# A change to a kernel

A Trainium2 kernel in raw Bass. Each change is traced through the code before it is run; then its result is given, and at the end why.

## The kernel

This version passes the check below. Parts that the changes do not touch are left out, as marked.

~~~python
from contextlib import ExitStack
import concourse.bass as bass
from concourse import mybir
F32 = mybir.dt.float32
F32R = mybir.dt.float32r
ALU = mybir.AluOpType
ACT = mybir.ActivationFunctionType
AX = mybir.AxisListType.X
P = 128
def wait(eng, sem, value):
    if not (isinstance(value, int) and value <= 0):
        eng.wait_ge(sem, value)
class Chain:
    def __init__(self, eng, sem):
        self.eng, self.sem, self.base, self.n = eng, sem, 0, 0
    def step(self, ins):
        ins.then_inc(self.sem, 1)
        self.n += 1
        self.eng.wait_ge(self.sem, self.base + self.n)
    def enter(self, i, per_round):
        self.first, self.per_round = self.n, per_round
        self.base = (i - 1) * per_round
    def leave(self, rounds):
        assert self.n == self.first + self.per_round, (self.n - self.first, self.per_round)
        self.base, self.n = 0, self.first + rounds * self.per_round
def xattn_moe_kernel(nc, x, ctx, Wq, bq, Wk, bk, Wv, bv, nw, router_w, sw1, sb1, sw2, sb2,
                     ew1, eb1, ew2, eb2, out):
    B, LQ, D = x.shape
    NK, KD = ctx.shape[1:]
    E, _, H = ew1.shape
    T = B * LQ
    NT = T // P
    HB = H // P
    KT = NK // P
    TAIL = NK - KT * P
    TAILE = TAIL + TAIL % 2
    NKT = KT + 1
# ... lines 38 to 47 stand in the diff
    NG = len(GROUPS)
    def tile_rows(j):
# ... lines 50 to 56 stand in the diff
        def sem(name):
            return st.enter_context(nc.semaphore(name))
# ... lines 59 to 69 stand in the diff
        ph1 = ExitStack()
        craw = [sb(f"craw{u}", [P, NKT, KD], F32, ph1) for u in range(2)]
        cnat = sb("cnat", [P, NKT, 2 * KD], F32R, ph1)
        cT = [sb(f"cT{u}", [P, KT * P + TAILE], F32R, ph1) for u in range(2)]
        probs = [sb(f"probs{s}", [P, NK + NK % 2], F32, ph1) for s in range(2)]
# ... lines 75 to 80 stand in the diff
        qh = [sb(f"qh{u}", [P, LQ], F32R, ph1) for u in range(2)]
        ql = [sb(f"ql{u}", [P, LQ], F32R, ph1) for u in range(2)]
        oT = sb("oT", [KD, LQ], F32, ph1)
        st6 = sb("st6", [P, NT, 6], F32, ph1)
# ... lines 85 to 97 left out
        rows = sb("rows", [NCOL, P], F32, ph1)
# ... lines 99 to 103 left out
        wqT = sb("wqT", [P, D], F32, ph1)
        wk2T = sb("wk2T", [P, 2 * KD + 1], F32, ph1)
        wqk = sb("wqk", [P, 2 * KD + 1], F32, ph1)
        rwT = sb("rwT", [P, E], F32, ph1)
# ... lines 108 to 132 stand in the diff
        PV = ps[0:KD, 6, 0:LQ]
        MI = ps[:, 7, :]
        x_in0, x_in1, setup_in = sem("x_in0"), sem("x_in1"), sem("setup_in")
        ctx_in = [sem("ctx_in0"), sem("ctx_in1")]
        cpv_in = [sem("cpv_in0"), sem("cpv_in1")]
        w_in = [sem("w_in0"), sem("w_in1")]
        consts = sem("consts")
        setT, setT_out = sem("setT"), sem("setT_out")
        setM, setM_out = sem("setM"), sem("setM_out")
        c_hi, w_hi = sem("c_hi"), sem("w_hi")
        c_split = sem("c_split")
        w_split = sem("w_split")
        pool_chain, dve_chain = sem("pool_chain"), sem("dve_chain")
        stats1, stats2_out = sem("stats1"), sem("stats2_out")
        ln1, ln2 = sem("ln1"), sem("ln2")
        cT_full, cT_out = sem("cT_full"), sem("cT_out")
        xnT_full, xnT_out = sem("xnT_full"), sem("xnT_out")
        q_full, qh_out, q_out = sem("q_full"), sem("qh_out"), sem("q_out")
        s_done = sem("s_done")
        bias_done = sem("bias_done")
        exp_done = sem("exp_done")
        pt_full = sem("pt_full")
        pt0_out, pt1_out = sem("pt0_out"), sem("pt1_out")
        pv_done, oT_out = sem("pv_done"), sem("oT_out")
        o_done, x1_out = sem("o_done"), sem("x1_out")
# ... lines 158 to 171 stand in the diff
            def load_keys(dst, b, done):
                nc.sync.dma_start(dst[:, 0:KT, :], ctx[b, 0:KT * P, :].rearrange("(p j) d -> p j d", j=KT)).then_inc(done, 16)
                nc.sync.dma_start(dst[0:TAIL, KT, :], ctx[b, KT * P:NK, :]).then_inc(done, 16)
            def load_weights(w1, w2, u):
                nc.sync.dma_start(wraw[u][:, 0:H], w1).then_inc(w_in[u], 16)
                nc.sync.dma_start(wraw[u][:, H:2 * H].rearrange("p (j o) -> p j o", j=HB),
                                  w2.rearrange("(j p) o -> p j o", p=P)).then_inc(w_in[u], 16)
# ... lines 179 to 193 stand in the diff
            load_weights(sw1, sw2, 0)
# ... lines 195 to 204 stand in the diff
                if not (isinstance(b, int) and (b == 0 or b == B - 1)):
                    wait(sp, pv_done, b)
# ... lines 207 to 209 left out
            with sp.Fori(1, PAIRS - 1) as i:
                batch(2 * i, 0, False)
# ... lines 212 to 233 stand in the diff
            gp.affine_select(out=ident[:], in_=ident[:], compare_op=ALU.not_equal, fill=1.0, base=0,
                             pattern=[[-1, P]], channel_multiplier=1).then_inc(consts, 1)
            gp.memset(eps1[:], 1e-5)
            gp.memset(eps2[:], 1e-8)
            ch.step(gp.memset(mhalf[:], -0.5))
            def split_ctx(b, k):
                pool.wait_ge(c_hi, b + 1)
                gp.tensor_tensor(cnat[:, :, KD:2 * KD], craw[k][:], cnat[:, :, 0:KD].bitcast(F32),
                                 ALU.subtract).then_inc(c_split, 1)
            def split_weights(n, e, u):
                pool.wait_ge(w_hi, n + 1)
                gp.tensor_tensor(Wl[:, e, :], wraw[u][:], Wh[:, e, :].bitcast(F32), ALU.subtract).then_inc(w_split, 1)
            def norm1(b):
                wait(pool, xnT_full, b)
                t = bass.ts(b, 2)
                ch.step(gp.tensor_tensor(xn[:], xa[:, t, :], mv1[:, t, 0:1].broadcast_to([P, 2, D]), ALU.subtract))
                gp.tensor_tensor(xn[:], xn[:], rstd1[:, 1, t].unsqueeze(2).broadcast_to([P, 2, D]),
                                 ALU.mult).then_inc(ln1, 1)
                gp.tensor_tensor(xa[:, t, :], xa[:, t, :],
                                 bvB[:].unsqueeze(1).broadcast_to([P, 2, D]), ALU.add).then_inc(xb_out, 1)
# ... lines 254 to 259 stand in the diff
                ch.step(gp.tensor_tensor(lnt[:, 3, :], lnt[:, 2, :], mhalf[:, 0:2], ALU.pow))
                ch.step(gp.tensor_tensor(lnt[:, 4, :], mv2[:, :, 1], lnt[:, 3, :], ALU.mult))
                ch.step(gp.tensor_tensor(lnt[:, 5, :], lnt[:, 4, :], lnt[:, 3, :], ALU.mult))
                ch.step(gp.tensor_tensor(lnt[:, 6, :], lnt[:, 5, :], eps2[:], ALU.add))
                ch.step(gp.tensor_tensor(lnt[:, 7, :], lnt[:, 6, :], mhalf[:, 0:2], ALU.pow))
                ch.step(gp.tensor_tensor(lnt[:, 0, :], lnt[:, 7, :], lnt[:, 3, :], ALU.mult))
                gp.tensor_tensor(yn[:], yn[:], lnt[:, 0, :].unsqueeze(2).broadcast_to([P, 2, D]),
                                 ALU.mult).then_inc(ln2, 1)
            split_ctx(0, 0)
# ... lines 269 to 275 stand in the diff
            def cycle(b, k):
                if not (isinstance(b, int) and b >= B - 2):
                    norm1(b + 2)
                if not (isinstance(b, int) and b < 2):
                    norm2(b - 2)
                split_weights(b, E if isinstance(b, int) and b == 0 else b - 1, k)
                if not (isinstance(b, int) and b >= B - 2):
                    split_ctx(b + 2, k)
            cycle(0, 0)
            cycle(1, 1)
            with pool.Fori(1, PAIRS - 1) as i:
                ch.enter(i, 2 * (1 + 7))
                cycle(2 * i, 0)
                cycle(2 * i + 1, 1)
            ch.leave(PAIRS - 2)
            cycle(B - 2, 0)
            cycle(B - 1, 1)
# ... lines 293 to 318 stand in the diff
            act.wait_ge(setT, 4)
            a.copy(wqT[:], ps[:, 0, 0:D]).then_inc(setT_out, 1)
            a.copy(cols[:], ps[:, 2, 0:NCOL]).then_inc(setT_out, 1)
            a.copy(rwT[:], ps[:, 3, 0:E]).then_inc(setT_out, 1)
            act.wait_ge(setM, 3)
            a.copy(wqk[:], ps[:, 0, 0:2 * KD + 1]).then_inc(setM_out, 1)
            def ctx_groups(b, k, gs):
                for g in gs:
# ... lines 327 to 329 left out
                    a.copy(cT[k][:, j0 * P:j0 * P + w], PT[g % 2][:, 0:w]).then_inc(cT_out, 1)
            def queriesT(b):
                act.wait_ge(xnT_full, b + 1)
                a.copy(xnT[:], MI[:, 0:LQ]).then_inc(xnT_out, 1)
            def queries(b, k):
                act.wait_ge(q_full, b + 1)
                a.activation(qh[k][:], MI[:, 0:LQ], ACT.Identity, bias=bqk[:, 0:1]).then_inc(qh_out, 1)
            def ctx_hi(b, k):
                wait(act, ctx_in[k], (b + (2 - k)) * 16)
                wait(act, cT_full, NG * b)
                a.copy(cnat[:, :, 0:KD], craw[k][:]).then_inc(c_hi, 1)
            def weights_hi(n, e, u):
                wait(act, w_in[u], (n + (2 - u)) * 16)
                a.copy(Wh[:, e, :], wraw[u][:]).then_inc(w_hi, 1)
# ... lines 344 to 371 left out
            def cycle(b, k):
                first = isinstance(b, int) and b == 0
                last = isinstance(b, int) and b == B - 1
                more = not (isinstance(b, int) and b >= B - 2)
                if not last:
                    ctx_groups(b + 1, 1 - k, (0, 1))
                exps(2 * b + 1, k, 1)
                if more:
                    queriesT(b + 2)
                if not last:
                    ctx_groups(b + 1, 1 - k, (2, 3))
                weights_hi(b, E if first else b - 1, k)
                if more:
                    queries(b + 2, k)
                prob_groups(b, k, (0, 1))
                if not last:
                    exps(2 * b + 2, 1 - k, 0)
                if more:
                    ctx_hi(b + 2, k)
                prob_groups(b, k, (2, 3))
                if not first:
                    attn_out(b - 1)
                if not (isinstance(b, int) and b < 2):
                    normedT(b - 2)
            cycle(0, 0)
            cycle(1, 1)
            with act.Fori(1, PAIRS - 1) as i:
                cycle(2 * i, 0)
                cycle(2 * i + 1, 1)
            cycle(B - 2, 0)
            cycle(B - 1, 1)
            weights_hi(B, B - 1, 0)
# ... lines 404 to 410 stand in the diff
                wait(act, split_out, n - 1)
                a.activation(rl[n % 2][:], ps[:, j, :], ACT.Relu, bias=bias).then_inc(relu_out, 1)
            def shared(c):
# ... lines 414 to 423 stand in the diff
                    shared(n // HB - 1)
                if n == YT_AT:
                    normedT(B - 1)
                if n == LOGITS_AT:
# ... lines 428 to 449 stand in the diff
            tr(ps[:, 3, 0:E], rw_s[:], ident[0:E, 0:E]).then_inc(setT, 1)
            pe.wait_ge(setT_out, 6)
            mm(ps[:, 0, 0:2 * KD + 1], wqT[:], wk2T[:], start=True, stop=True).then_inc(setM, 1)
            mm(ps[:, 1, 0:1], wk2T[:, 0:2 * KD], cols[:, BQ:BQ + 1], start=True, stop=True).then_inc(setM, 1)
            mm(ps[:, 2, 0:1], bqrep[:], cols[:, BK:BK + 1], start=True, stop=True).then_inc(setM, 1)
            def ctx_groups(b, gs):
                for g in gs:
# ... lines 457 to 459 left out
                    if isinstance(b, int) and (b == 0 or b == 1 and g < 2):
                        wait(pe, cT_out, NG * b + g - 1)
# ... lines 462 to 470 left out
            def queriesT(b):
                pe.wait_ge(ln1, b + 1)
                wait(pe, x1_out, b - 3)
                wait(pe, q_out, b)
# ... lines 475 to 557 left out
            def cycle(b, k):
                first = isinstance(b, int) and b == 0
# ... lines 560 to 599 left out
            LAG = 3
            def up(n, e, j, xs):
                wait(pe, relu_out, n - 3)
                w = slice(j * P, (j + 1) * P)
                mm(ps[:, j, :], Wh[:, e, w], xTh[:, xs], start=True, stop=False)
                mm(ps[:, j, :], Wh[:, e, w], xTl[:, xs], start=False, stop=False)
                mm(ps[:, j, :], Wl[:, e, w], xTh[:, xs], start=False, stop=True).then_inc(up_done, 1)
            def down(n, e, j, y):
                pe.wait_ge(split_out, n + 1)
                w = slice(H + j * P, H + (j + 1) * P)
                mm(ps[:, y, :], Wh[:, e, w], hh[j][:], start=(j == 0), stop=False)
                mm(ps[:, y, :], Wl[:, e, w], hh[j][:], start=False, stop=False)
                last = mm(ps[:, y, :], Wh[:, e, w], hl[j][:], start=False, stop=(j == HB - 1))
                last.then_inc(down_done, 1)
            def down_shared(n):
                c = n // HB
# ... lines 616 to 644 stand in the diff
                if n >= LAG:
                    down_shared(n - LAG)
                if n == PROJECT_AT:
                    project(B - 1)
                if n == YT_AT:
# ... lines 650 to 676 stand in the diff
            ch = Chain(dve, dve_chain)
            def stats2(b):
# ... lines 679 to 695 left out
            v.tensor_copy(wk2T[:, KD:2 * KD], ps[:, 1, 0:KD]).then_inc(setT_out, 1)
            dve.wait_ge(setT_out, 4)
            v.tensor_copy(wk2T[:, 2 * KD:2 * KD + 1], cols[:, BK:BK + 1]).then_inc(setT_out, 1)
            v.tensor_copy(bqrep[:], cols[:, BQ:BQ + 1].broadcast_to([P, P])).then_inc(setT_out, 1)
# ... lines 700 to 748 left out
            def cycle(b, k):
                later = not (isinstance(b, int) and b < 2)
                if later:
                    x1(b - 2)
                if not (isinstance(b, int) and b == 0):
                    row_sums(b - 1, 1 - k)
                if later:
                    ch.step(stats2(b - 2))
                    wait(dve, ln2, b - 2)
                prob_groups(b, k, (0,))
                if later:
                    moments2()
                prob_groups(b, k, (1, 2, 3))
                if not (isinstance(b, int) and b == B - 1):
                    row_max(2 * b + 2, 1 - k, 0)
                if not (isinstance(b, int) and b >= B - 2):
                    queries(b + 2, k)
                if not (isinstance(b, int) and b == B - 1):
                    row_max(2 * b + 3, 1 - k, 1)
                if later:
                    normedT(b - 2)
# ... lines 770 to 779 left out
            def last_x1(b):
# ... lines 781 to 784 left out
                dve.wait_ge(ln2, b)
                moments2()
            def split_shared(n):
# ... lines 788 to 810 stand in the diff
                split_shared(n)
            last_x1(B - 1)
            for n in range(3, YT_AT):
# ... lines 814 to 817 left out
            dve.wait_ge(nexp, 1)
            ch.step(v.tensor_scalar(pr[:], pr[:], 1.0, None, ALU.add))
            ch.step(v.reciprocal(pr[:], pr[:]))
            v.tensor_tensor(rk[0][:], pr[:].unsqueeze(2).broadcast_to([P, NT, E, E]),
                            pr[:].unsqueeze(3).broadcast_to([P, NT, E, E]), ALU.is_equal).then_inc(equal_out, 1)
# ... lines 823 to 825 left out
            for n in range(LOGITS_AT + 1, TIES_AT):
                split_shared(n)
            dve.wait_ge(ties_out, 1)
# ... lines 829 to 864 stand in the diff
_OUTS = [((8, 256, 128), 'float32')]
def kernel(**inputs):
# ... lines 867 to 883 left out
~~~

## The check

Each version is built for the chip and then run in the instruction-level simulator with its race detector on. The run must end, and the outputs must be finite and agree with the reference within bounds. A version can fail by a data race, a semaphore race, a deadlock, NaN or inf, wrong values, a read of memory that it has not written, or a refusal by the build. The simulator fills memory that was never written with NaN and refuses most reads of bytes that still belong to an earlier tile.

## Change 1, to the kernel above

~~~diff
--- before.py
+++ after.py
@@ -38,10 +38,12 @@
     NE = E + 1
     CH = 512
     NC = T // CH
-    BLK = NE * HB
     SH = NC * HB
-    RB = E * HB
-    NCOL = BLK + 4 + E
+    TOPK = 2
+    KJ = TOPK * NT
+    SLT = TOPK * T // P + E - 1
+    SLW = SLT + SLT % 2
+    NCOL = HB + 4
     PAIRS = B // 2
     assert D == P and LQ == 2 * P and 2 * KD == P and T % CH == 0 and B % 2 == 0
     GROUPS = [(a, min(a + 4, NKT)) for a in range(0, NKT, 4)]
@@ -50,7 +52,8 @@
         return P if j < KT else TAIL
     xt = x.rearrange("b (s p) d -> p (b s) d", p=P)
     ot = out.rearrange("b (s p) d -> p (b s) d", p=P)
-    comb_d = nc.dram_tensor("comb_scratch", (E, T), F32, kind="Internal").ap()
+    yn_d = nc.dram_tensor("normed_scratch", (T + 1, D), F32, kind="Internal").ap()
+    eo_d = nc.dram_tensor("expert_out_scratch", (TOPK * T + SLT * P, D), F32, kind="Internal").ap()
     with ExitStack() as st:
         def sb(name, shape, dt=F32, ctx_=None):
             return (ctx_ or st).enter_context(nc.sbuf_tensor(name, shape, dt))
@@ -59,11 +62,11 @@
         xa = sb("xa", [P, NT, D])
         xTh = sb("xTh", [P, T], F32R)
         xTl = sb("xTl", [P, T], F32R)
-        Wh = sb("Wh", [P, NE, 2 * H], F32R)
-        Wl = sb("Wl", [P, NE, 2 * H], F32R)
+        W = sb("W", [P, 2, NE, 2 * H], F32R)
+        Wh, Wl = W[:, 0], W[:, 1]
         ident = sb("ident", [P, P])
         cols = sb("cols", [P, NCOL])
-        B1, BQ, BK, NW, SB2, EB2 = 0, BLK, BLK + 1, BLK + 2, BLK + 3, BLK + 4
+        B1, BQ, BK, NW, SB2 = 0, HB, HB + 1, HB + 2, HB + 3
         sharedT = sb("sharedT", [P, T])
         rwTh = sb("rwTh", [P, E], F32R)
         rwTl = sb("rwTl", [P, E], F32R)
@@ -75,6 +78,7 @@
         cpv = [sb(f"cpv{u}", [P, NKT, KD], F32, ph1) for u in range(2)]
         pT = [sb(f"pT{u}", [P, NKT, LQ], F32, ph1) for u in range(2)]
         wraw = [sb(f"wraw{u}", [P, 2 * H], F32, ph1) for u in range(2)]
+        zrow = sb("zrow", [1, D], F32, ph1)
         xn = sb("xn", [P, 2, D], F32, ph1)
         yn = sb("yn", [P, 2, D], F32, ph1)
         xnT = sb("xnT", [P, LQ], F32, ph1)
@@ -108,25 +112,54 @@
         bqk = sb("bqk", [P, 2], F32, ph1)
         bqrep = sb("bqrep", [P, P], F32, ph1)
         ph1.close()
-        comb = sb("comb", [P, NT, E])
         pr = sb("pr", [P, NT, E])
         rank = sb("rank", [P, NT, E])
-        den = sb("den", [P, NT])
         lowi = sb("lowi", [P, E, E])
+        low128 = sb("low128", [P, E, E])
         rl = [sb(f"rl{i}", [P, CH]) for i in range(2)]
         hh = [sb(f"hh{j}", [P, CH], F32R) for j in range(HB)]
         hl = [sb(f"hl{j}", [P, CH], F32R) for j in range(HB)]
+        rk = [sb(f"rk{i}", [P, NT, E, E]) for i in range(2)]
+        both = sb("both", [P, NT, E], F32R)
+        first = sb("first", [P, NT, E])
+        msum = [sb("msum", [P, E]), sb("msumR", [P, E], F32R)]
+        cw = [sb(f"cw{i}", [P, NT, E]) for i in range(3)]
+        wts = sb("wts", [P, TOPK, NT])
+        den = sb("den", [P, NT])
+        cmp16 = sb("cmp16", [P, E, NT])
+        cmpE = sb("cmpE", [P, E, E])
+        ntile = sb("ntile", [P, E])
+        off = sb("off", [P, 2, E])
+        slot = sb("slot", [P, TOPK, NT])
+        sloti = sb("sloti", [P, 2, TOPK, NT], mybir.dt.int32)
+        slo = sb("slo", [P, TOPK, NT])
+        shi = sb("shi", [P, TOPK, NT])
+        inv = [sb(f"inv{i}", [P, SLW]) for i in range(5)]
+        cmpT = sb("cmpT", [1, SLT, E])
+        texp = sb("texp", [1, SLT])
+        upper = [sb("upper", [P, P]), sb("upperR", [P, P], F32R)]
+        ones = [sb("ones", [P, P]), sb("onesR", [P, P], F32R)]
+        io1 = sb("io1", [P, P])
+        io128 = sb("io128", [P, SLW])
+        iden = sb("iden", [P, KJ])
+        junk = sb("junk", [P, SLW])
+        ixg = sb("ixg", [P, SLW], mybir.dt.uint32)
+        ixs = sb("ixs", [P, SLW], mybir.dt.uint32)
+        expert_of = sb("expert_of", [1, SLT], mybir.dt.int32)
+        row_in = [sb(f"row_in{i}", [P, 1], mybir.dt.uint32) for i in range(2)]
+        row_out = [sb(f"row_out{i}", [P, 1], mybir.dt.uint32) for i in range(2)]
+        xg = [sb(f"xg{i}", [P, D]) for i in range(2)]
+        txh = [sb(f"txh{i}", [P, P], F32R) for i in range(2)]
+        txl = [sb(f"txl{i}", [P, P], F32R) for i in range(2)]
+        ysb = [sb(f"ysb{i}", [P, D]) for i in range(2)]
+        b1B = sb("b1B", [P, E, H])
+        b2B = sb("b2B", [P, E, D])
         ph2 = ExitStack()
-        rk = [sb(f"rk{i}", [P, NT, E, E], F32, ph2) for i in range(2)]
+        hot_lo = sb("hot_lo", [P, KJ, P], F32R, ph2)
+        hot = sb("hot", [P, KJ, SLW], F32, ph2)
+        hot_id = sb("hot_id", [P, KJ, SLW], F32R, ph2)
         ph2.close()
-        ph3 = ExitStack()
-        combT = sb("combT", [E, T], F32, ph3)
-        ph3.close()
-        tmp = [sb(f"tmp{i}", [P, CH]) for i in range(2)]
-        fin = sb("fin", [P, CH])
-        outs = sb("outs", [P, CH // P, D])
-        acc = sb("acc", [P, CH])
-        cb = sb("cb", [P, E, T])
+        eo = sb("eo", [P, TOPK, NT, D])
         ps = st.enter_context(nc.psum_tensor("ps", [P, 8, 512], F32))
         S = ps[:, 0:4, :].rearrange("p a b -> p (a b)")
         PT = [ps[:, 4, :], ps[:, 5, :]]
@@ -158,14 +191,30 @@
         yT_full, yTh_out, yT_out = sem("yT_full"), sem("yTh_out"), sem("yT_out")
         lg_full = sem("lg_full")
         xb_out, bqk_out, rinv_out = sem("xb_out"), sem("bqk_out"), sem("rinv_out")
-        nexp, comb_done, combT_full, combT_out = sem("nexp"), sem("comb_done"), sem("combT_full"), sem("combT_out")
-        comb_st, cb_in0, cb_in1 = sem("comb_st"), sem("cb_in0"), sem("cb_in1")
+        nexp, sel_out, pos_full, slots_out = sem("nexp"), sem("sel_out"), sem("pos_full"), sem("slots_out")
+        inv_full, tables = sem("inv_full"), sem("tables")
         equal_out, ties_out = sem("equal_out"), sem("ties_out")
-        up_done, relu_out, hh_out, split_out = sem("up_done"), sem("relu_out"), sem("hh_out"), sem("split_out")
+        iotas, iotas_r = sem("iotas"), sem("iotas_r")
+        yn_st, bias_in, eo_in = sem("yn_st"), sem("bias_in"), [sem("eo_in0"), sem("eo_in1")]
+        up_done, relu_out, split_out = sem("up_done"), sem("relu_out"), sem("split_out")
         down_done = sem("down_done")
-        shared_out, tmp_out, acc_out = sem("shared_out"), sem("tmp_out"), sem("acc_out")
-        finT_full, outs_out, out_st = sem("finT_full"), sem("outs_out"), sem("out_st")
-        PROJECT_AT, YT_AT, LOGITS_AT, TIES_AT, COMB_AT = 1, 7, 8, 12, (4, 6, 8, 10)
+        shared_out, sT_full, sT_out = sem("shared_out"), sem("sT_full"), sem("sT_out")
+        rows_out = sem("rows_out")
+        gathered, scattered = [sem("gathered0"), sem("gathered1")], [sem("scattered0"), sem("scattered1")]
+        tx_full, txh_out, txl_out, tup_full, tup_out = sem("tx_full"), sem("txh_out"), sem("txl_out"), sem("tup_full"), sem("tup_out")
+        th_full, thh_out, thl_out, td_full, ty_half, ty_out = sem("th_full"), sem("thh_out"), sem("thl_out"), sem("td_full"), sem("ty_half"), sem("ty_out")
+        comb_out, out_st = sem("comb_out"), sem("out_st")
+        def there(i):
+            return not isinstance(i, int) or 0 <= i < SLT
+        def slot_tiles(eng, cycle):
+            for i in range(4):
+                cycle(i // 2, i % 2)
+            with eng.Fori(2, SLT // 2 - 1) as h:
+                cycle(h, 0)
+                cycle(h, 1)
+            for i in range(SLT // 2 * 2 - 2, SLT + 3):
+                cycle(i // 2, i % 2)
+        PROJECT_AT, YT_AT, LOGITS_AT, TIES_AT = 1, 7, 8, 12
         block = st.enter_context(nc.Block())
         @block.sync
         def _(sp):
@@ -179,15 +228,14 @@
             nc.sync.dma_start(xa[:, 0:4, :], xt[:, 0:4, :]).then_inc(x_in0, 16)
             nc.sync.dma_start(wq_s[:], Wq).then_inc(setup_in, 16)
             nc.sync.dma_start(wk_s[:], Wk).then_inc(setup_in, 16)
-            nc.sync.dma_start(rows[0:E * HB, :], eb1.rearrange("e (j p) -> (e j) p", p=P)).then_inc(setup_in, 16)
-            nc.sync.dma_start(rows[E * HB:BLK, :], sb1.rearrange("(j p) -> j p", p=P)).then_inc(setup_in, 16)
+            nc.sync.dma_start(rows[0:HB, :], sb1.rearrange("(j p) -> j p", p=P)).then_inc(setup_in, 16)
             for r, v in ((BQ, bq), (BK, bk), (NW, nw), (SB2, sb2)):
                 nc.sync.dma_start(rows[r:r + 1, :], v.rearrange("(a p) -> a p", a=1)).then_inc(setup_in, 16)
             nc.sync.dma_start(rw_s[:], router_w).then_inc(setup_in, 16)
             nc.sync.dma_start(wv_s[:], Wv).then_inc(setup_in, 16)
             nc.sync.dma_start(bvB[:], bv.partition_broadcast(P)).then_inc(setup_in, 16)
-            nc.sync.dma_start(rows[EB2:NCOL, :], eb2).then_inc(setup_in, 16)
             sp.wait_ge(consts, 1)
+            nc.sync.dma_start(yn_d[T:T + 1, :], zrow[:]).then_inc(bias_in, 16)
             load_keys(craw[0], 0, ctx_in[0])
             load_keys(craw[1], 1, ctx_in[1])
             nc.sync.dma_start(xa[:, 4:NT, :], xt[:, 4:NT, :]).then_inc(x_in1, 16)
@@ -195,10 +243,15 @@
             load_weights(ew1[0], ew2[0], 1)
             load_keys(cpv[0], 0, cpv_in[0])
             load_keys(cpv[1], 1, cpv_in[1])
+            def store_normed(b):
+                sp.wait_ge(ln2, b + 1)
+                nc.sync.dma_start(yn_d[bass.ts(b, LQ), :].rearrange("(s p) d -> p s d", p=P), yn[:]).then_inc(yn_st, 16)
             def batch(b, u, last):
                 if not last:
                     wait(sp, c_split, b + 1)
                     load_keys(craw[u], b + 2, ctx_in[u])
+                if not (isinstance(b, int) and b < 2):
+                    store_normed(b - 2)
                 if not (last and u == 1):
                     wait(sp, w_split, b + 1)
                     load_weights(ew1[b + 1], ew2[b + 1], u)
@@ -212,22 +265,28 @@
                 batch(2 * i + 1, 1, False)
             batch(B - 2, 0, True)
             batch(B - 1, 1, True)
-            sp.wait_ge(w_split, NE)
-            for c in range(NC):
-                sp.wait_ge(combT_out, c + 1)
-                t = slice(c * CH, (c + 1) * CH)
-                nc.sync.dma_start(comb_d[:, t], combT[:, t]).then_inc(comb_st, 16)
-                sp.wait_ge(comb_st, 16 * (c + 1))
-                nc.sync.dma_start(cb[:, :, t], comb_d[:, t].partition_broadcast(P)).then_inc(
-                    cb_in0 if c == 0 else cb_in1, 16)
-            with sp.Fori(0, NC) as c:
-                sp.wait_ge(outs_out, c + 1)
-                nc.sync.dma_start(ot[:, bass.ts(c, CH // P), :], outs[:]).then_inc(out_st, 16)
-            sp.wait_ge(out_st, 16 * NC)
+            store_normed(B - 2)
+            store_normed(B - 1)
+            sp.wait_ge(x1_out, B)
+            nc.sync.dma_start(b1B[:], eb1.partition_broadcast(P)).then_inc(bias_in, 16)
+            nc.sync.dma_start(b2B[:], eb2.partition_broadcast(P)).then_inc(bias_in, 16)
+            sp.wait_ge(scattered[0], 16 * ((SLT + 1) // 2))
+            sp.wait_ge(scattered[1], 16 * (SLT // 2))
+            for c in range(2):
+                for k in range(TOPK):
+                    t = slice(c * NT // 2, (c + 1) * NT // 2)
+                    nc.sync.dma_start(eo[:, k, t, :], eo_d[k * T:(k + 1) * T, :].rearrange(
+                        "(t p) d -> p t d", p=P)[:, t, :]).then_inc(eo_in[c], 16)
+            for c in range(4):
+                t = slice(c * NT // 4, (c + 1) * NT // 4)
+                sp.wait_ge(comb_out, c + 1)
+                nc.sync.dma_start(ot[:, t, :], xa[:, t, :]).then_inc(out_st, 16)
+            sp.wait_ge(out_st, 16 * 4)
         @block.gpsimd
         def _(pool):
             ch = Chain(pool, pool_chain)
             gp = nc.gpsimd
+            gp.memset(zrow[:], 0.0)
             gp.memset(craw[0][:, KT, :], 0.0)
             gp.memset(craw[1][:, KT, :], 0.0).then_inc(consts, 1)
             ch.step(gp.memset(ident[:], 0.0))
@@ -254,6 +313,7 @@
             def norm2(b):
                 pool.wait_ge(stats2_out, b + 1)
                 wait(pool, yT_full, b)
+                wait(pool, yn_st, b * 16)
                 gp.tensor_tensor(lnt[:, 2, :], mv2[:, :, 1], eps1[:, 0:2], ALU.add)
                 ch.step(gp.tensor_tensor(yn[:], xa[:, bass.ts(b, 2), :],
                                          mv2[:, :, 0].unsqueeze(2).broadcast_to([P, 2, D]), ALU.subtract))
@@ -269,7 +329,7 @@
             pool.wait_ge(stats1, 1)
             ch.step(gp.tensor_tensor(rstd1[:, 0, :], mv1[:, :, 1], eps1[:], ALU.add))
             ch.step(gp.tensor_tensor(rstd1[:, 1, :], rstd1[:, 0, :], mhalf[:], ALU.pow))
-            pool.wait_ge(setup_in, 16 * 12)
+            pool.wait_ge(setup_in, 16 * 10)
             norm1(0)
             split_ctx(1, 1)
             norm1(1)
@@ -293,26 +353,42 @@
             split_weights(B, B - 1, 0)
             norm2(B - 2)
             norm2(B - 1)
-            pool.wait_ge(yT_full, B)
-            ch.step(gp.memset(lowi[:], 1.0))
-            ch.step(gp.affine_select(out=lowi[:], in_=lowi[:], compare_op=ALU.is_gt, fill=0.0, base=0,
-                                     pattern=[[1, E], [-1, E]], channel_multiplier=0))
+            for dst, fill in ((lowi, 1.0), (low128, float(P))):
+                ch.step(gp.memset(dst[:], fill))
+                ch.step(gp.affine_select(out=dst[:], in_=dst[:], compare_op=ALU.is_gt, fill=0.0, base=0,
+                                         pattern=[[1, E], [-1, E]], channel_multiplier=0))
+            gp.memset(ones[0][:], 1.0)
+            ch.step(gp.memset(upper[0][:], 1.0))
+            gp.affine_select(out=upper[0][:], in_=upper[0][:], compare_op=ALU.is_gt, fill=0.0, base=0,
+                             pattern=[[1, P]], channel_multiplier=-1)
+            gp.iota(io1[:], pattern=[[1, P]], base=0, channel_multiplier=0, allow_small_or_imprecise_dtypes=True)
+            gp.iota(io128[:], pattern=[[P, SLW]], base=0, channel_multiplier=0, allow_small_or_imprecise_dtypes=True)
+            gp.iota(iden[:], pattern=[[P, KJ]], base=1, channel_multiplier=1, allow_small_or_imprecise_dtypes=True)
+            gp.iota(junk[:], pattern=[[P, SLW]], base=TOPK * T + 1, channel_multiplier=1,
+                    allow_small_or_imprecise_dtypes=True).then_inc(iotas, 1)
             pool.wait_ge(equal_out, 1)
             gp.tensor_tensor(rk[0][:], rk[0][:], lowi[:].unsqueeze(1).broadcast_to([P, NT, E, E]),
                              ALU.mult).then_inc(ties_out, 1)
-            def sums(c):
-                for e in range(E):
-                    pool.wait_ge(tmp_out, E * c + e + 1)
-                    if e == E - 1:
-                        wait(pool, finT_full, c)
-                    src = sharedT[:, bass.ts(c, CH)] if e == 0 else acc[:]
-                    dst = fin[:] if e == E - 1 else acc[:]
-                    gp.tensor_tensor(dst, src, tmp[e % 2][:], ALU.add).then_inc(acc_out, 1)
-                    pool.wait_ge(acc_out, E * c + e + 1)
-            pool.wait_ge(shared_out, NC)
-            sums(0)
-            with pool.Fori(1, NC) as c:
-                sums(c)
+            def gather(q):
+                gp.indirect_dma_start(xg[q][:], None, yn_d, bass.IndirectOffsetOnAxis(row_in[q][:], 0)).then_inc(gathered[q], 16)
+            def scatter(q):
+                gp.indirect_dma_start(eo_d, bass.IndirectOffsetOnAxis(row_out[q][:], 0), ysb[q][:], None).then_inc(scattered[q], 16)
+            def cycle(h, q):
+                i = 2 * h + q
+                if there(i + 2):
+                    pool.wait_ge(rows_out, i + 3)
+                    gp.nop(nofuse=True)
+                    gather(q)
+                if there(i - 3):
+                    pool.wait_ge(ty_out, i - 2)
+                    gp.nop(nofuse=True)
+                    scatter(1 - q)
+            pool.wait_ge(yn_st, 16 * B)
+            pool.wait_ge(bias_in, 16 * 3)
+            pool.wait_ge(rows_out, 2)
+            gather(0)
+            gather(1)
+            slot_tiles(pool, cycle)
         @block.scalar
         def _(act):
             a = nc.scalar
@@ -404,7 +480,7 @@
             attn_out(B - 1)
             normedT(B - 2)
             def relu_shared(n):
-                j, bias = n % HB, cols[:, B1 + RB + n % HB:B1 + RB + n % HB + 1]
+                j, bias = n % HB, cols[:, B1 + n % HB:B1 + n % HB + 1]
                 act.wait_ge(up_done, n + 1)
                 wait(act, down_done, n - 3)
                 a.activation(hh[j][:], ps[:, j, :], ACT.Relu, bias=bias)
@@ -414,10 +490,6 @@
                 act.wait_ge(down_done, HB * (c + 1))
                 a.activation(sharedT[:, c * CH:(c + 1) * CH], ps[:, 4 + c % 2, :], ACT.Identity,
                              bias=cols[:, SB2:SB2 + 1]).then_inc(shared_out, 1)
-            def relu(c, m):
-                act.wait_ge(up_done, SH + RB * c + m + 1)
-                act.wait_ge(split_out, SH + RB * c + m - 1)
-                a.activation(rl[m % 2][:], ps[:, m % HB, :], ACT.Relu, bias=cols[:, B1 + m:B1 + m + 1]).then_inc(relu_out, 1)
             for n in range(SH):
                 relu_shared(n)
                 if n % HB == HB - 1 and n > HB:
@@ -428,22 +500,25 @@
                     act.wait_ge(lg_full, 1)
                     a.activation(pr[:].rearrange("p t e -> p (t e)"), MI[:, LQ:LQ + NT * E], ACT.Exp,
                                  scale=-1.0).then_inc(nexp, 1)
-            for m in range(RB):
-                relu(0, m)
-                if m == HB - 1:
-                    shared(NC - 1)
-                if m in COMB_AT:
-                    g = COMB_AT.index(m)
-                    act.wait_ge(combT_full, g + 1)
-                    a.copy(combT[:, g * CH:(g + 1) * CH], MI[0:E, :]).then_inc(combT_out, 1)
-            with act.Fori(1, NC) as c:
-                for m in range(RB):
-                    relu(c, m)
+            shared(NC - 1)
+            def cycle(h, q):
+                i = 2 * h + q
+                if there(i + 1):
+                    tile_x(i + 1, 1 - q)
+                if there(i):
+                    act.wait_ge(th_full, i + 1)
+                    a.activation(hh[q][:], ps[:, 3 + q, :], ACT.Relu).then_inc(thh_out, 1)
+            def tile_x(i, q):
+                act.wait_ge(tx_full, i + 1)
+                wait(act, tup_full, i - 1)
+                a.activation(txh[q][:], ps[:, 7 * q, 0:P], ACT.Copy, scale=cols[:, NW:NW + 1]).then_inc(txh_out, 1)
+            tile_x(0, 0)
+            slot_tiles(act, cycle)
         @block.tensor
         def _(pe):
             mm, tr = nc.tensor.matmul, nc.tensor.transpose
             pe.wait_ge(consts, 2)
-            pe.wait_ge(setup_in, 16 * 12)
+            pe.wait_ge(setup_in, 16 * 10)
             tr(ps[:, 0, 0:D], wq_s[:], ident[:]).then_inc(setT, 1)
             tr(ps[:, 1, 0:KD], wk_s[:], ident[0:KD, 0:KD]).then_inc(setT, 1)
             tr(ps[:, 2, 0:NCOL], rows[:], ident[0:NCOL, 0:NCOL]).then_inc(setT, 1)
@@ -616,29 +691,6 @@
                 if n % HB == 0:
                     wait(pe, shared_out, c - 1)
                 down(n, E, n % HB, 4 + c % 2)
-            def down_routed(c, m):
-                e, j = m // HB, m % HB
-                if j == 0:
-                    if e >= 3:
-                        pe.wait_ge(tmp_out, E * c + e - 2)
-                    elif isinstance(c, int) and c == 0:
-                        pe.wait_ge(shared_out, min(3 + e, NC))
-                    else:
-                        pe.wait_ge(tmp_out, E * (c - 1) + LAST_IN[e] + 1)
-                down(SH + RB * c + m, e, j, 4 + e % 3)
-            LAST_IN = [max(f for f in range(E) if f % 3 == e) for e in range(3)]
-            def out_transposes(c):
-                pe.wait_ge(acc_out, E * (c + 1))
-                wait(pe, outs_out, c)
-                for t in range(CH // P):
-                    last = tr(MI[:, t * P:(t + 1) * P], fin[:, t * P:(t + 1) * P], ident[:])
-                last.then_inc(finT_full, 1)
-            def comb_rows(g):
-                pe.wait_ge(comb_done, 1)
-                wait(pe, combT_out, g)
-                for t in range(CH // P):
-                    last = tr(MI[0:E, t * P:(t + 1) * P], comb[:, g * (CH // P) + t, :], ident[:])
-                last.then_inc(combT_full, 1)
             pe.wait_ge(w_split, NE)
             for n in range(SH):
                 up(n, E, n % HB, slice(n // HB * CH, (n // HB + 1) * CH))
@@ -650,27 +702,64 @@
                     normedT(B - 1, B, B)
                 if n == LOGITS_AT:
                     router()
-            def chunk(c):
-                for m in range(RB):
-                    up(SH + RB * c + m, m // HB, m % HB, bass.ts(c, CH))
-                    if m >= LAG:
-                        down_routed(c, m - LAG)
-                    elif isinstance(c, int) and c == 0:
-                        down_shared(SH + m - LAG)
-                    else:
-                        down_routed(c - 1, RB + m - LAG)
-                    if isinstance(c, int) and c == 0:
-                        if m in COMB_AT:
-                            comb_rows(COMB_AT.index(m))
-                    elif m == 8:
-                        out_transposes(c - 1)
-            chunk(0)
-            pe.wait_ge(combT_out, NC)
-            with pe.Fori(1, NC) as c:
-                chunk(c)
-            for m in range(RB - LAG, RB):
-                down_routed(NC - 1, m)
-            out_transposes(NC - 1)
+            for n in range(SH - LAG, SH):
+                down_shared(n)
+            pe.wait_ge(iotas_r, 1)
+            pe.wait_ge(sel_out, 1)
+            pos, cnt, invp = ps[:, 6, 0:NT * E], ps[:, 6, NT * E:NT * E + E], ps[:, 6, 256:256 + SLW]
+            flat = both[:].rearrange("p t e -> p (t e)")
+            mm(pos, upper[1][:], flat, start=True, stop=False)
+            for t in range(1, NT):
+                mm(ps[:, 6, t * E:NT * E], ones[1][:], flat[:, 0:(NT - t) * E], start=False, stop=(t == NT - 1))
+            mm(cnt, ones[1][:], msum[1][:], start=True, stop=True).then_inc(pos_full, 1)
+            for c in range(NC):
+                pe.wait_ge(shared_out, c + 1)
+                pe.wait_ge(nexp, 1)
+                wait(pe, sT_out, c)
+                for t in range(CH // P):
+                    last = tr(MI[:, t * P:(t + 1) * P], sharedT[:, c * CH + t * P:c * CH + (t + 1) * P], ident[:])
+                last.then_inc(sT_full, 1)
+            for half in range(2):
+                pe.wait_ge(slots_out, half + 1)
+                for j in range(half * KJ // 2, (half + 1) * KJ // 2):
+                    last = mm(invp, hot_lo[:, j, :], hot_id[:, j, :], start=(j == 0), stop=(j == KJ - 1))
+            last.then_inc(inv_full, 1)
+            pe.wait_ge(sT_out, NC)
+            pe.wait_ge(tables, 1)
+            def tile_xT(i, q, n):
+                pe.wait_ge(gathered[q], 16 * n)
+                wait(pe, txl_out, i - 1)
+                tr(ps[:, 7 * q, 0:P], xg[q][:], ident[:]).then_inc(tx_full, 1)
+            def cycle(h, q):
+                i = 2 * h + q
+                if there(i):
+                    e = pe.value_load(expert_of[0:1, bass.ts(i, 1)], min_val=0, max_val=E - 1)
+                    pe.wait_ge(txl_out, i + 1)
+                    wait(pe, tup_out, i - 1)
+                    y = ps[:, 1 + q, :]
+                    mm(y, txh[q][:], W[:, 0, e, 0:H], start=True, stop=False)
+                    mm(y, txl[q][:], W[:, 0, e, 0:H], start=False, stop=False)
+                    mm(y, txh[q][:], W[:, 1, e, 0:H], start=False, stop=True).then_inc(tup_full, 1)
+                if there(i + 1):
+                    tile_xT(i + 1, 1 - q, h + 1 + q)
+                if there(i - 2):
+                    e = pe.value_load(expert_of[0:1, bass.ts(i - 2, 1)], min_val=0, max_val=E - 1)
+                    pe.wait_ge(thl_out, i - 1)
+                    wait(pe, ty_out, i - 3)
+                    for j in range(HB):
+                        w, k = slice(H + j * P, H + (j + 1) * P), slice(j * P, (j + 1) * P)
+                        mm(ps[:, 5 + q, 0:2 * D].rearrange("p (a d) -> p a d", a=2), hh[q][:, k], W[:, :, e, w],
+                           start=(j == 0), stop=False)
+                        last = mm(ps[:, 5 + q, 0:D], hl[q][:, k], W[:, 0, e, w], start=False, stop=(j == HB - 1))
+                    last.then_inc(td_full, 1)
+                if there(i):
+                    pe.wait_ge(tup_out, i + 1)
+                    wait(pe, thl_out, i - 1)
+                    for j in range(HB):
+                        last = tr(ps[:, 3 + q, j * P:(j + 1) * P], rl[q][:, j * P:(j + 1) * P], ident[:])
+                    last.then_inc(th_full, 1)
+            tile_xT(0, 0, 1)
+            slot_tiles(pe, cycle)
         @block.vector
         def _(dve):
             v = nc.vector
@@ -788,23 +877,6 @@
                 dve.wait_ge(relu_out, n + 1)
                 v.tensor_tensor(hl[n % HB][:], rl[n % 2][:], hh[n % HB][:].bitcast(F32),
                                 ALU.subtract).then_inc(split_out, 1)
-            def split(c, m):
-                j = m % HB
-                dve.wait_ge(relu_out, SH + RB * c + m + 1)
-                dve.wait_ge(down_done, SH + RB * c + m - 3)
-                v.tensor_copy(hh[j][:], rl[m % 2][:]).then_inc(hh_out, 1)
-                dve.wait_ge(hh_out, RB * c + m + 1)
-                v.tensor_tensor(hl[j][:], rl[m % 2][:], hh[j][:].bitcast(F32), ALU.subtract).then_inc(split_out, 1)
-            def weigh(c, e):
-                dve.wait_ge(down_done, SH + RB * c + HB * (e + 1))
-                wait(dve, acc_out, E * c + e - 1)
-                v.scalar_tensor_tensor(out=tmp[e % 2][:], in0=ps[:, 4 + e % 3, :], scalar=cols[:, EB2 + e:EB2 + e + 1],
-                                       in1=cb[:, e, bass.ts(c, CH)], op0=ALU.add, op1=ALU.mult).then_inc(tmp_out, 1)
-            def store(c):
-                dve.wait_ge(finT_full, c + 1)
-                wait(dve, out_st, 16 * c)
-                v.tensor_tensor(outs[:], MI[:].rearrange("p (t d) -> p t d", d=D),
-                                xa[:, bass.ts(c, CH // P), :], ALU.add).then_inc(outs_out, 1)
             last_x1(B - 2)
             normedT(B - 2)
             for n in range(0, 3):
@@ -829,36 +901,119 @@
             ch.step(v.tensor_tensor(rk[1][:], rk[1][:], rk[0][:], ALU.add))
             split_shared(TIES_AT)
             ch.step(v.tensor_reduce(rank[:], rk[1][:], AX, ALU.add))
-            ch.step(v.scalar_tensor_tensor(out=comb[:], in0=rank[:], scalar=1.5, in1=pr[:], op0=ALU.is_lt, op1=ALU.mult))
             split_shared(TIES_AT + 1)
-            ch.step(v.tensor_reduce(den[:], comb[:], AX, ALU.add))
+            dve.wait_ge(iotas, 1)
+            v.tensor_copy(upper[1][:], upper[0][:])
+            v.tensor_copy(ones[1][:], ones[0][:]).then_inc(iotas_r, 1)
+            v.tensor_scalar(first[:], rank[:], 0.5, None, ALU.is_lt)
+            ch.step(v.tensor_scalar(both[:], rank[:], 1.5, None, ALU.is_lt))
+            ch.step(v.tensor_reduce(msum[0][:], both[:].bitcast(F32).rearrange("p t e -> p e t"), AX, ALU.add))
+            v.tensor_copy(msum[1][:], msum[0][:]).then_inc(sel_out, 1)
+            for n in range(TIES_AT + 2, SH):
+                split_shared(n)
+            ch.step(v.tensor_tensor(cw[0][:], first[:], pr[:], ALU.mult))
+            ch.step(v.tensor_tensor(cw[1][:], both[:].bitcast(F32), pr[:], ALU.mult))
+            v.tensor_reduce(wts[:, 0, :], cw[0][:], AX, ALU.add)
+            ch.step(v.tensor_tensor(cw[2][:], cw[1][:], cw[0][:], ALU.subtract))
+            ch.step(v.tensor_reduce(wts[:, 1, :], cw[2][:], AX, ALU.add))
+            ch.step(v.tensor_tensor(den[:], wts[:, 0, :], wts[:, 1, :], ALU.add))
             ch.step(v.tensor_scalar(den[:], den[:], 1e-6, None, ALU.add))
             ch.step(v.reciprocal(den[:], den[:]))
-            v.tensor_tensor(comb[:], comb[:], den[:].unsqueeze(2).broadcast_to([P, NT, E]), ALU.mult).then_inc(comb_done, 1)
-            for n in range(TIES_AT + 2, SH):
-                split_shared(n)
-            for m in range(RB):
-                split(0, m)
-                if m in (14, 16, 18):
-                    if m == 14:
-                        dve.wait_ge(cb_in0, 16)
-                    if m == 16:
-                        dve.wait_ge(comb_st, 32)
-                    weigh(0, m // 2 - 7)
-                if m % HB == 3 and m // HB >= 4:
-                    weigh(0, m // HB - 1)
-            dve.wait_ge(cb_in1, 16 * (NC - 1))
-            with dve.Fori(1, NC) as c:
-                for m in range(RB):
-                    split(c, m)
-                    if m == 3:
-                        weigh(c - 1, E - 1)
-                    elif m % HB == 3:
-                        weigh(c, m // HB - 1)
-                    if m == 9:
-                        store(c - 1)
-            weigh(NC - 1, E - 1)
-            store(NC - 1)
+            ch.step(v.tensor_tensor(wts[:], wts[:], den[:].unsqueeze(1).broadcast_to([P, TOPK, NT]), ALU.mult))
+            dve.wait_ge(pos_full, 1)
+            pos, cnt, invp = ps[:, 6, 0:NT * E], ps[:, 6, NT * E:NT * E + E], ps[:, 6, 256:256 + SLW]
+            ch.step(v.tensor_tensor(cmp16[:], cnt.unsqueeze(2).broadcast_to([P, E, NT]),
+                                    io128[:, 0:NT].unsqueeze(1).broadcast_to([P, E, NT]), ALU.is_gt))
+            ch.step(v.tensor_reduce(ntile[:], cmp16[:], AX, ALU.add))
+            ch.step(v.tensor_tensor(cmpE[:], low128[:], ntile[:].unsqueeze(1).broadcast_to([P, E, E]), ALU.mult))
+            ch.step(v.tensor_reduce(off[:, 0, :], cmpE[:], AX, ALU.add))
+            ch.step(v.scalar_tensor_tensor(out=off[:, 1, :], in0=ntile[:], scalar=float(P), in1=off[:, 0, :],
+                                           op0=ALU.mult, op1=ALU.add))
+            ch.step(v.tensor_tensor(cw[0][:], pos.rearrange("p (t e) -> p t e", e=E),
+                                    off[:, 0, :].unsqueeze(1).broadcast_to([P, NT, E]), ALU.add))
+            ch.step(v.tensor_tensor(cw[1][:], cw[0][:], first[:], ALU.mult))
+            ch.step(v.tensor_tensor(cw[2][:], cw[0][:], both[:].bitcast(F32), ALU.mult))
+            v.tensor_reduce(slot[:, 0, :], cw[1][:], AX, ALU.add)
+            ch.step(v.tensor_reduce(slot[:, 1, :], cw[2][:], AX, ALU.add))
+            ch.step(v.tensor_tensor(slot[:, 1, :], slot[:, 1, :], slot[:, 0, :], ALU.subtract))
+            ch.step(v.tensor_copy(sloti[:, 0], slot[:]))
+            ch.step(v.tensor_scalar(sloti[:, 1], sloti[:, 0], P - 1, None, ALU.bitwise_and))
+            ch.step(v.tensor_copy(slo[:], sloti[:, 1]))
+            ch.step(v.tensor_tensor(shi[:], slot[:], slo[:], ALU.subtract))
+            slo_, shi_ = slo[:].rearrange("p k t -> p (k t)"), shi[:].rearrange("p k t -> p (k t)")
+            dve.wait_ge(yn_st, 16 * B)
+            ch.step(v.tensor_tensor(hot[:], io128[:].unsqueeze(1).broadcast_to([P, KJ, SLW]),
+                                    shi_.unsqueeze(2).broadcast_to([P, KJ, SLW]), ALU.is_equal))
+            v.tensor_tensor(hot_id[:], hot[:], iden[:].unsqueeze(2).broadcast_to([P, KJ, SLW]), ALU.mult)
+            for half in range(2):
+                j = slice(half * KJ // 2, (half + 1) * KJ // 2)
+                v.tensor_tensor(hot_lo[:, j, :], io1[:].unsqueeze(1).broadcast_to([P, KJ // 2, P]),
+                                slo_[:, j].unsqueeze(2).broadcast_to([P, KJ // 2, P]), ALU.is_equal).then_inc(slots_out, 1)
+            ch.step(v.tensor_tensor(cmpT[:], io128[0:1, 0:SLT].unsqueeze(2).broadcast_to([1, SLT, E]),
+                                    off[0:1, 1, :].unsqueeze(1).broadcast_to([1, SLT, E]), ALU.is_ge))
+            ch.step(v.tensor_reduce(texp[:], cmpT[:], AX, ALU.add))
+            v.tensor_scalar(expert_of[:], texp[:], float(E - 1), None, ALU.min)
+            def add_shared(c):
+                dve.wait_ge(sT_full, c + 1)
+                t = slice(c * CH // P, (c + 1) * CH // P)
+                v.tensor_tensor(xa[:, t, :], MI[:].rearrange("p (t d) -> p t d", d=D), xa[:, t, :],
+                                ALU.add).then_inc(sT_out, 1)
+            for c in range(NC):
+                add_shared(c)
+            dve.wait_ge(inv_full, 1)
+            v.tensor_scalar(inv[0][:], invp, 0.5, None, ALU.is_lt)
+            ch.step(v.tensor_scalar(inv[1][:], invp, T + 0.5, float(-T), ALU.is_gt, ALU.mult))
+            v.scalar_tensor_tensor(out=inv[2][:], in0=inv[0][:], scalar=T + 1.0, in1=invp, op0=ALU.mult, op1=ALU.add)
+            ch.step(v.tensor_tensor(inv[3][:], inv[0][:], junk[:], ALU.mult))
+            v.tensor_tensor(inv[2][:], inv[2][:], inv[1][:], ALU.add)
+            ch.step(v.tensor_tensor(inv[4][:], inv[3][:], invp, ALU.add))
+            v.tensor_scalar(ixg[:], inv[2][:], -1.0, None, ALU.add)
+            v.tensor_scalar(ixs[:], inv[4][:], -1.0, None, ALU.add).then_inc(tables, 1)
+            def tile_x(i, q):
+                dve.wait_ge(txh_out, i + 1)
+                v.scalar_tensor_tensor(out=txl[q][:], in0=ps[:, 7 * q, 0:P], scalar=cols[:, NW:NW + 1],
+                                       in1=txh[q][:].bitcast(F32), op0=ALU.mult, op1=ALU.subtract).then_inc(txl_out, 1)
+            def cycle(h, q):
+                i = 2 * h + q
+                if there(i):
+                    e = dve.value_load(expert_of[0:1, bass.ts(i, 1)], min_val=0, max_val=E - 1)
+                    dve.wait_ge(tup_full, i + 1)
+                    v.tensor_tensor(rl[q][:], ps[:, 1 + q, :], b1B[:, e, :], ALU.add).then_inc(tup_out, 1)
+                if there(i + 1):
+                    tile_x(i + 1, 1 - q)
+                if there(i + 3):
+                    rows_in(i + 3, 1 - q)
+                if there(i - 1):
+                    dve.wait_ge(thh_out, i)
+                    v.scalar_tensor_tensor(out=hl[1 - q][:], in0=ps[:, 4 - q, :], scalar=0.0,
+                                           in1=hh[1 - q][:].bitcast(F32), op0=ALU.max, op1=ALU.subtract).then_inc(thl_out, 1)
+                if there(i - 2):
+                    e = dve.value_load(expert_of[0:1, bass.ts(i - 2, 1)], min_val=0, max_val=E - 1)
+                    dve.wait_ge(td_full, i - 1)
+                    wait(dve, scattered[q], 16 * (h - 1))
+                    v.tensor_copy(row_out[q][:], ixs[:, bass.ts(i - 2, 1)])
+                    v.tensor_tensor(ysb[q][:], ps[:, 5 + q, 0:D], b2B[:, e, :], ALU.add).then_inc(ty_half, 1)
+                    dve.wait_ge(ty_half, i - 1)
+                    v.tensor_tensor(ysb[q][:], ps[:, 5 + q, D:2 * D], ysb[q][:], ALU.add).then_inc(ty_out, 1)
+            def rows_in(i, q):
+                v.tensor_copy(row_in[q][:], ixg[:, bass.ts(i, 1)]).then_inc(rows_out, 1)
+            dve.wait_ge(tables, 1)
+            rows_in(0, 0)
+            rows_in(1, 1)
+            dve.wait_ge(bias_in, 16 * 3)
+            tile_x(0, 0)
+            rows_in(2, 0)
+            slot_tiles(dve, cycle)
+            for c in range(4):
+                if c % 2 == 0:
+                    dve.wait_ge(eo_in[c // 2], 32)
+                for k in range(TOPK):
+                    for t in range(c * NT // 4, (c + 1) * NT // 4):
+                        last = v.scalar_tensor_tensor(out=xa[:, t, :], in0=eo[:, k, t, :], scalar=wts[:, k, t:t + 1],
+                                                      in1=xa[:, t, :], op0=ALU.mult, op1=ALU.add)
+                    if k < TOPK - 1:
+                        ch.step(last)
+                last.then_inc(comb_out, 1)
 _INS = ['x', 'ctx_512', 'L0_xattn_Wq', 'L0_xattn_bq', 'L0_xattn_Wk', 'L0_xattn_bk', 'L0_xattn_Wv', 'L0_xattn_bv',
         'L0_ffn_norm_weight', 'L0_ffn_router_w', 'L0_ffn_sw1', 'L0_ffn_sb1', 'L0_ffn_sw2', 'L0_ffn_sb2',
         'L0_ffn_ew1', 'L0_ffn_eb1', 'L0_ffn_ew2', 'L0_ffn_eb2']
~~~

### Trace

1. Hunks in order.
- Constants: `TOPK`, `KJ`, `SLT`, `SLW`, `NCOL = HB + 4`.
- DRAM: `yn_d`, `eo_d` replace `comb_d`.
- SBUF: `W` holds `Wh`/`Wl`; `zrow` is added in `ph1`; routing tables and tile buffers follow `ph1`; `hot_lo`, `hot`, `hot_id` sit in `ph2`; `eo` follows `ph2`.
- Semaphores: `yn_st`, `bias_in`, `gathered`, `scattered`, `tx_*`, `th_*`, `ty_*` and others, plus `slot_tiles`.
- SP: ten setup loads, `zrow` store, `store_normed`, bias loads, `eo` loads, output stores.
- Pool: `zrow` memset, `yn_st` wait, iotas, gathers and scatters.
- ACT, PE and DVE: routed chunks replaced by a slot-tile pipeline over banks 0 to 7.

2. Sizes. T = 2048, NT = 16. `split_weights(B, B - 1, 0)` puts E = 8. `m % HB == 3` and four PSUM banks put HB = 4 and H = 512. KJ = 32, SLT = 32 + 7 = 39, SLW = 40. `slot_tiles` covers 0..3, then h = 2..17 (tiles 4..35), then 36..41. At i = 35, `rows_in(i + 3)` is tile 38, inside range. At i = 41, only `there(i - 3)` holds. No index leaves the tables.

3. Setup count: Wq, Wk, sb1, four rows, router, Wv and bvB make 10, matching `16 * 10`. Rows 0..3 are sb1 and 4..7 the vectors, so NCOL = 8 is filled.

4. Can `store_normed` stall SP? Pool `norm2(b)` waits `yn_st, b * 16`, which is stores 0..b-1. Store b-1 is issued in SP batch b+1 after `ln2 >= b`, which is Pool's previous cycle. The `w_split` and `c_split` waits ahead of it are met by earlier Pool cycles. At most one `yn_st` store is in flight, so that count is unambiguous.

5. Routing arithmetic. `upper` is 1 for column > partition, so the first matmul counts earlier tokens of the tile and the `ones` matmuls add earlier tiles. `cnt` uses `start=True` in bank 6 after `pos` is closed; the bits clear but the data stay, per the Trainium skill's PSUM page. `invp` starts after `slots_out`, which follows every DVE read of `pos`. `iden` = 128*kj + p + 1, at most 4096. An empty slot gives ixg = T (the zero row) and ixs = 4096 + p + 128*tile, unique and inside `eo_d`.

6. DVE read-after-write without a wait? `inv[2]` is written unstepped, but `ch.step(inv[3])` lies between it and its reuse, and DVE is strict FIFO. `wts[:, 0]`, `slot[:, 0]` and `inv[0]` have the same shape and also close. `ysb[q]` has its own `ty_half` wait.

7. Tile pipeline, middle trip i = 10 (h = 5, q = 0). PE: `txl_out >= 11`, banks 1+q free at `tup_out >= 9`, and `tile_xT(11, 1, 6)` waits for six gathers on parity 1 (tiles 1,3,..,11), correct. Down of tile 8 uses bank 5 after `ty_out >= 7` (tile 6). The transposes use bank 3 after `thl_out >= 9` (tile 8). ACT writes `hh[0]` after `th_full >= 11`, issued behind the down of tile 8. DVE writes `ysb[0]` after `scattered[0] >= 64`, tiles 0,2,4,6. Counts close.

8. Is `xg[q]` overwritten early? The gather of tile 12 waits `rows_out >= 13`; `rows_in(12)` follows `tile_x(10)`, which depends on `tx_full >= 11`. The PE has read tile 10. `row_in[0]` is free for the same reason, since that PE transpose waited for its gather.

9. Deadlock? PE cycle i needs `tup_out >= i + 1` only for the last transposes, and DVE issues that first in cycle i. DVE `tile_x(i + 1)` needs the PE transpose placed before. `thh_out >= i` is from ACT's previous cycle. Nothing is circular. Last trips: i = 40 finishes tile 38 on DVE, i = 41 scatters it.

10. Reused memory. Offsets from the start of `ph1`, taking the odd tail and four groups as NK = 1601, NKT = 13 (the shape line is not printed): `craw` to 6656, `cnat` 13312, `cT` 26128, `probs` 38944, `cpv` 45600, `pT` 72224, `wraw` 80416, `zrow` 80416..80928, then `xn`, `yn`.
Later buffers: `hl` ends 22016, `rk` 30208, the small tables and `ysb` 44328, `b1B` 60712, `b2B` 64808, `hot_lo` 64808..81192, `hot` to 86312, `hot_id` to 91432. With about 107000 bytes of permanent buffers the later region is near 198500, under 208 KiB.

11. Iotas over `probs1`/`cpv0`: Pool has waited `stats2_out >= B`, behind the last attention. `b1B` over `cpv1`/`pT` follows `x1_out >= B`. `hot` over `yn` follows `yn_st >= 16 * B`.

12. Does anything protect `zrow`? SP issues `dma_start(yn_d[T:T + 1, :], zrow[:]).then_inc(bias_in, 16)`, which reads partition 0 of 80416..80928. DVE writes `hot_lo` over those bytes. The waits ahead include `iotas`, `pos_full` and `yn_st, 16 * B`. The only waits on `bias_in` are Pool's, after `ties_out`, and DVE's `dve.wait_ge(bias_in, 16 * 3)`, after `tables`. Both are too late.

13. Could another signal carry that completion? The `yn_st` stores share SP's queue with the `zrow` store, but the Trainium skill's DMA page says completion is not FIFO per issuing engine and that a wait on the DMA's own semaphore is what orders it. `consts` orders only the memset ahead of the read. ACT and PE never wait on `bias_in`. The read of `zrow` and the write of `hot_lo` are unordered. Padding of tens of bytes leaves an overlap, as 776 bytes of `hot_lo` lie beyond the start of `zrow`.

14. Remaining places. `eo` overwrites `hot_lo` only after all scatters, behind `inv_full`. Output stores follow `comb_out`. Banks 0, 6 and 7 are released by `split_out`, `tables` and `sT_out` before tile use.

15. The numerics, counts and bank hand-overs hold. The one access left open is `hot_lo` over the still unacknowledged read of `zrow`. In time the store is long done, so values should be right; a checker going by semaphores would report a data race. One that credits queue order would let the kernel pass. The forecast is a data race, with real doubt.

Verdict before the run: it fails with a data race (chance of passing: 48 in 100).

### Result

The version passed the check.

## Why change 1 passed

A near version failed with a data race:

~~~text
RaceCondition: Single-core race (core 0)
WRITE(hot) without proper synchronization with prior op READ(yn) that updates yn_st to 128, but this WRITE only waited on yn_st >= 112. The prior op is SDMA packets on HWDGE queue of SP (qSPDynamicHW) engines 0,1,2,3,4,5,6,7,8,9,10,11,12,13,14,15 (#70 on engine 0).
Prior Instruction I-191 :  SP DMACopy wait:S[ln2]>=8 out=[dt.float32@normed_scratch_set+229376:[[128, 128], [16384, 2], [1, 128]]] in=[dt.float32@yn_set:[[256, 128], [128, 2], [1, 128]]] queue=qSPDynamicHW mode=Copy oob_is_err=True cce_op=AluOpType.bypass single_packet=False ant_dge_precooked=True  update:S[yn_st]+=16
[cut]
~~~

From that version to this one:

~~~diff
--- before.py
+++ after.py
@@ -378,9 +378,9 @@
                 if there(i + 2):
                     pool.wait_ge(rows_out, i + 3)
-                    gp.engine_nop()
+                    gp.nop(nofuse=True)
                     gather(q)
                 if there(i - 3):
                     pool.wait_ge(ty_out, i - 2)
-                    gp.engine_nop()
+                    gp.nop(nofuse=True)
                     scatter(1 - q)
             pool.wait_ge(yn_st, 16 * B)
@@ -942,4 +942,5 @@
             ch.step(v.tensor_tensor(shi[:], slot[:], slo[:], ALU.subtract))
             slo_, shi_ = slo[:].rearrange("p k t -> p (k t)"), shi[:].rearrange("p k t -> p (k t)")
+            dve.wait_ge(yn_st, 16 * B)
             ch.step(v.tensor_tensor(hot[:], io128[:].unsqueeze(1).broadcast_to([P, KJ, SLW]),
                                     shi_.unsqueeze(2).broadcast_to([P, KJ, SLW]), ALU.is_equal))
~~~

The easiest place to break is the `ph2` memory reused over batch-phase buffers. `hot` lands on `yn`, which the SP queue's last `store_normed` still reads. The added line `dve.wait_ge(yn_st, 16 * B)` before the write of `hot` closes it: 128 is the full count of eight stores.

The near version lacks that line. Its message names WRITE(hot) against READ(yn), which updates `yn_st` to 128, with only 112 waited for. The 112 likely comes through Pool's `wait(pool, yn_st, b * 16)` in `norm2(B - 1)`, with b = 7. The other hunk, `gp.engine_nop()` to `gp.nop(nofuse=True)`, does not touch this pair.

The `zrow` store is covered too, likely under `hot_lo`. It was issued earlier on the same SP queue. A `yn` store has 128 partitions and runs on all 16 engines, as the message lists. The deciding rule is in the Trainium skill's DMA page: a completion increment is a strongly ordered write, landing after every earlier write from its SDMA engine, and a completed later descriptor means earlier ones have finished reading. A full count over all 16 engines therefore covers the `zrow` transfer, whichever engines it used. That the checker reasons the same way is likely; no message shows it.

On a chip. No chip run of this version is shown, and a pass in the simulator leaves that open.

The trace in hindsight. Step 13 went wrong: "The read of `zrow` and the write of `hot_lo` are unordered." It took "not FIFO per issuing engine" as covering every pair. The page's example is a later k = 1 DMA, which says nothing about an earlier k = 16 one. Here the order is reversed: the later store is `yn[:]` over 128 partitions, so all 16 engines post increments after the earlier `zrow` work. `wait(pool, yn_st, b * 16)` in `norm2` together with `dve.wait_ge(yn_st, 16 * B)` would have shown it. Steps 12 and 15 inherit the error by treating `bias_in` as the only possible signal.

Step 11 did name the real risk, `hot` over `yn`, and its closing wait. Step 6 holds, because it names the intervening `ch.step` wait; queue order alone would not do, since the Vector page shows that two consecutive DVE instructions with no wait between them can read stale data. The recounted offsets in step 10 agree with the message on `hot` over `yn`.

To carry over. When reused SBUF was read by an HWDGE DMA, look for a wait on the full count of a later DMA on the same queue that uses every engine the earlier one used; it covers the earlier read. Where no such later DMA is waited for, the last one still needs its own full count before a compute instruction overwrites those bytes, here 128 and not 112.
